# A change to a kernel

A Trainium2 kernel in raw Bass. Each change is traced through the code before it is run; then its result is given, and at the end why.

## The inputs

From the reference program:

~~~python
kernel_name = 'mk_perceiver_d1_seqx_r4_670a15'
~~~

The reference program's inputs, by name, type and shape:

~~~text
x: float32 [4, 256, 256]
ctx_1024: float32 [4, 4096, 256]
L0_xattn_w1_w: float32 [256, 256]
L0_xattn_w1_b: float32 [256]
L0_xattn_w2_w: float32 [256, 512]
L0_xattn_w2_b: float32 [256]
L0_attn_q_w: float32 [256, 256]
L0_attn_q_b: float32 [256]
L0_attn_k_w: float32 [256, 256]
L0_attn_k_b: float32 [256]
L0_attn_v_w: float32 [256, 256]
L0_attn_v_b: float32 [256]
L0_attn_o_w: float32 [256, 256]
L0_attn_o_b: float32 [256]
L0_ffn_gate_w: float32 [8, 256]
L0_ffn_wg: float32 [8, 1024, 256]
L0_ffn_wu: float32 [8, 1024, 256]
L0_ffn_wd: float32 [8, 256, 1024]
~~~

## The kernel

This version passes the check below. Parts that the changes do not touch are left out, as marked.

~~~python
import concourse.bass as bass
from concourse import mybir
from contextlib import ExitStack
F32 = mybir.dt.float32
F32R = mybir.dt.float32r
I32 = mybir.dt.int32
BF16 = mybir.dt.bfloat16
ALU = mybir.AluOpType
ACT = mybir.ActivationFunctionType
X_AXIS = mybir.AxisListType.X
P = 128
BATCH, NTOK, D = 4, 256, 256
KEYS = 4096
TOK = BATCH * NTOK
TILES = TOK // P
TPB = NTOK // P
DUOS = TILES // 2
DC = D // P
KT = KEYS // P
BANK = 512
TPG = BANK // P
CHUNKS = KEYS // BANK
PIECES = KEYS // BANK
PAIR = 2
# ... lines 25 to 40 stand in the diff
NMAT = 3
MATGROUPS = MAT // BANK
SLOT_TILES = (TOK * TOPK + E * (P - 1)) // P
SLOTS = SLOT_TILES * P
SPARE = P // 2
# ... lines 46 to 55 stand in the diff
AHEAD = 4
EPS = 1e-5
LOWEST = -3.0e38
MASKED = -1.0e30
FIRST = 1
EPB = E // BATCH
PPB = EPB * NMAT
STEPS = MAT // BANK
KPI = 2
IPK = IC // KPI
def perceiver(nc, x, ctx, w1_w, w1_b, w2_w, w2_b, q_w, q_b, k_w, k_b, v_w, v_b, o_w, o_b,
              gate_w, wg, wu, wd, out):
    stack = ExitStack()
    with stack:
        def sb(name, cols, dt=F32):
            return stack.enter_context(nc.sbuf_tensor(name, [P, cols], dt))
        def sem(name):
            return stack.enter_context(nc.semaphore(name))
        up_dram = nc.dram_tensor("turned_up", [E, D, 2 * INNER], F32).ap()
        down_dram = nc.dram_tensor("turned_down", [E, P, MAT], F32).ap()
        x3_dram = nc.dram_tensor("normed_rows", [TOK + SPARE, D], F32).ap()
        y_dram = nc.dram_tensor("results_by_token", [RESULTS + P, D], F32).ap()
        region_a = sb("region_a", 2 * KT * D)
        region_s = sb("region_s", TPB * KEYS)
        region_w = sb("region_w", 4 * MAT)
        def cut(region, widths):
            at, parts = 0, []
            for w in widths:
                parts.append(region[:, at:at + w])
                at += w
            assert at <= region.shape[1], (at, region.shape)
            return parts
        ctx_sb = [region_a[:, n * KT * D:(n + 1) * KT * D].rearrange("p (t d) -> p t d", t=KT) for n in range(2)]
        scores = [region_s[:, n * KEYS:(n + 1) * KEYS] for n in range(TPB)]
        w_nat0, w_nat1, w_turn0, w_turn1 = cut(region_w, [MAT] * 4)
        w_nat, w_turn = [w_nat0, w_nat1], [w_turn0, w_turn1]
        xn_f, xnT_f, w1T_f, w1_nat, w2_nat, q_nat, k_nat, v_nat, o_nat = cut(
            region_s, [TILES * D, DC * TOK, DC * D, DC * D, DC * 2 * D, DC * D, DC * D, DC * D, DC * D])
# ... lines 94 to 106 stand in the diff
        x3n_f, x3nT_f, place_row_f, place_tile_f = cut(region_s, [TILES * D, DC * TOK, PICKS * P, PICKS * 2 * SLOT_TILES])
        x3n = x3n_f.rearrange("p (t d) -> p t d", t=TILES)
        place_row = place_row_f.rearrange("p (i r) -> p i r", i=PICKS)
        place_tile = place_tile_f.rearrange("p (i v j) -> p i v j", i=PICKS, v=2)
        x3nT = x3nT_f.rearrange("p (c n) -> p c n", c=DC)
        hid = [x3nT_f[:, n * INNER:(n + 1) * INNER] for n in range(2)]
        *xg, hidT0, hidT1, yt0, yt1, silu0, silu1 = cut(region_w, [D] * AHEAD + [INNER] * 2 + [D] * 2 + [INNER] * 2)
        hidT, yt, silu = [hidT0, hidT1], [yt0, yt1], [silu0, silu1]
        y_f = region_a[:, 0:2 * TILES * D]
        y_of = y_f.rearrange("p (t k d) -> p t k d", k=TOPK, t=TILES)
        xr_t = sb("residual", TILES * D)
# ... lines 118 to 120 left out
        def two_parts(name, cols):
            return [stack.enter_context(nc.sbuf_tensor(f"{name}_{part}", [P, cols], F32R)) for part in ("high", "low")]
# ... lines 123 to 125 left out
        val_hi, val_lo = [t[:, 0:2 * DC * BANK].rearrange("p (r k d) -> p r k d", r=4, k=PAIR) for t in wide_parts]
        bf_hi, bf_lo = [t[:, 2 * DC * BANK:].rearrange("p (n c k) -> p n c k", n=2, c=DC) for t in wide_parts]
# ... lines 128 to 130 left out
        w2T = sb("w2T", 2 * DC * D)[:, :].rearrange("p (c n) -> p c n", c=2 * DC)
        qwT = sb("qwT", DC * D)[:, :].rearrange("p (c n) -> p c n", c=DC)
        kwT = sb("kwT", DC * D)[:, :].rearrange("p (c n) -> p c n", c=DC)
        vwT = sb("vwT", DC * D)[:, :].rearrange("p (c n) -> p c n", c=DC)
        owT = sb("owT", DC * D)[:, :].rearrange("p (c n) -> p c n", c=DC)
        gwT = sb("gwT", DC * E)[:, :].rearrange("p (c e) -> p c e", c=DC)
# ... lines 137 to 145 stand in the diff
        ones = sb("ones", P)
        b1c = sb("b1_cols", DC)
        qbc = sb("qb_cols", DC)
        kbc = sb("kb_cols", DC)
        b2r = sb("b2_rows", D)
        vbc = sb("vb_cols", DC)
        obr = sb("ob_rows", D)
# ... lines 153 to 165 left out
        x2nT = bfT
        hmax, hsum, hinv = [sb(name, len(UNITS) * HPC)[:, :].rearrange("p (u h) -> p u h", u=len(UNITS))
# ... lines 168 to 170 left out
        lo = sb("logits", TILES * E)[:, :].rearrange("p (t e) -> p t e", t=TILES)
# ... lines 172 to 189 left out
        before = sb("chosen_before", TILES * E)[:, :].rearrange("p (t e) -> p t e", t=TILES)
# ... lines 191 to 194 left out
        first = sb("first_tile", E)
# ... lines 196 to 199 left out
        psum = stack.enter_context(nc.psum_tensor("psum", [P, 8 * BANK], F32))
        bank = [psum[:, n * BANK:(n + 1) * BANK] for n in range(8)]
        consts = sem("consts")
        pool_step = sem("pool_step")
# ... lines 204 to 207 left out
        ctx_loaded = [[sem(f"ctx_loaded{n}_{q}") for q in range(4)] for n in range(2)]
# ... lines 209 to 223 left out
        fused_done, x1_ready = sem("fused_done"), sem("x1_ready")
        proj_done, proj_out = sem("proj_done"), sem("proj_out")
        rstd_ready, x2_turned, x2T_ready, biased = sem("rstd_ready"), sem("x2_turned"), sem("x2T_ready"), sem("biased")
        zeroed = sem("zeroed")
        masks_ready, sides_ready = sem("masks_ready"), sem("sides_ready")
        local_done, row_max, less_max, local_exp = sem("local_done"), sem("row_max"), sem("less_max"), sem("local_exp")
        row_sum, inv_ready, normed = sem("row_sum"), sem("inv_ready"), sem("normed")
        local_turned, localT_ready, localpv_done = sem("local_turned"), sem("localT_ready"), sem("localpv_done")
# ... lines 232 to 248 left out
        y_stored = [sem(f"y_stored{n}") for n in range(2)]
        y_loaded = [sem(f"y_loaded{n}") for n in range(TILES)]
        paused = sem("paused")
        out_ready, out_stored = sem("out_ready"), sem("out_stored")
# ... lines 253 to 273 stand in the diff
                 (k_nat.rearrange("p (c n) -> p c n", c=DC), k_w.rearrange("(c p) n -> p c n", p=P)),
                 (v_nat.rearrange("p (c n) -> p c n", c=DC), v_w.rearrange("(c p) n -> p c n", p=P)),
                 (o_nat.rearrange("p (c n) -> p c n", c=DC), o_w.rearrange("(c p) n -> p c n", p=P))]
        biases = [(obr[:, :], o_b.rearrange("(a n) -> a n", a=1).broadcast_to([P, D]))]
        for c in range(DC):
            biases.append((gwT[:, c, :], gate_w[:, c * P:(c + 1) * P].rearrange("e p -> p e")))
        biases += [(cols[:, :], b.rearrange("(c p) -> p c", p=P)) for cols, b in ((qbc, q_b), (kbc, k_b), (vbc, v_b))]
# ... lines 281 to 283 left out
        def _(sp):
# ... lines 285 to 307 left out
            def store_piece(b, k):
# ... lines 309 to 311 left out
                for a in range(QUADS):
                    rows = w_turn[k % 2][a * QUAD:(a + 1) * QUAD, :]
# ... lines 314 to 321 left out
            sp.wait_ge(consts, 1)
            sp.dma_start(x3_dram[TOK:TOK + SPARE, :], zeros[0:SPARE, 0:D]).then_inc(zero_stored, 16)
# ... lines 324 to 344 left out
            def load_up(j):
                n = j % 2
                rows = expert_of(up_dram, j)
# ... lines 348 to 350 left out
            def load_down(j):
                n = j % 2
                rows = expert_of(down_dram, j)
                if j >= 2:
                    sp.wait_ge(y_done, j - 1)
                sp.dma_start(w_down[n], rows.rearrange("a p n -> p (a n)")).then_inc(down_loaded[n], 16)
            sp.wait_ge(local_done, len(WORK))
# ... lines 358 to 379 left out
        def _(pool):
            for room in rooms:
                pool.sem_inc(room, FIRST)
            nc.gpsimd.memset(zeros, 0.0).then_inc(consts, 1)
            nc.gpsimd.iota(spare_row[:, :], pattern=[[0, 1]], base=RESULTS, channel_multiplier=1,
                           allow_small_or_imprecise_dtypes=True).then_inc(consts, 1)
            nc.gpsimd.iota(row_numbers[:, :], pattern=[[1, P]], base=0, channel_multiplier=0,
                           allow_small_or_imprecise_dtypes=True).then_inc(consts, 1)
            nc.gpsimd.iota(way_base[:, :].rearrange("p (n t) -> p n t", n=TOPK), pattern=[[1, TOPK], [P * TOPK, TILES]], base=-RESULTS,
                           channel_multiplier=TOPK, allow_small_or_imprecise_dtypes=True).then_inc(consts, 1)
            nc.gpsimd.memset(eps_c[:, :], EPS).then_inc(consts, 1)
            nc.gpsimd.memset(ones[:, :], 1.0).then_inc(consts, 1)
            nc.gpsimd.memset(ident[:, :], 0.0).then_inc(pool_step, 1)
            nc.gpsimd.memset(mask[0][:, :], 0.0).then_inc(pool_step, 1)
            nc.gpsimd.memset(mask[1][:, :], 0.0).then_inc(pool_step, 1)
            nc.gpsimd.memset(head_rows[:, :], 1.0).then_inc(pool_step, 1)
            nc.gpsimd.memset(lower_i, 1.0).then_inc(pool_step, 1)
            pool.wait_ge(pool_step, 5)
            nc.gpsimd.affine_select(out=ident[:, :], in_=ident[:, :], compare_op=ALU.not_equal, fill=1.0, base=0,
                                    pattern=[[-1, P]], channel_multiplier=1).then_inc(consts, 1)
            nc.gpsimd.affine_select(out=earlier[:, :], in_=ones[:, :], compare_op=ALU.is_gt, fill=0.0, base=0,
                                    pattern=[[1, P]], channel_multiplier=-1).then_inc(consts, 1)
            nc.gpsimd.affine_select(out=lower_i, in_=lower_i, compare_op=ALU.is_gt, fill=0.0, base=0,
                                    pattern=[[1, E], [-1, E]], channel_multiplier=0).then_inc(consts, 1)
            nc.gpsimd.iota(steps[:, :], pattern=[[P, E]], base=0, channel_multiplier=0,
                           allow_small_or_imprecise_dtypes=True).then_inc(pool_step, 1)
            pool.wait_ge(pool_step, 6)
            nc.gpsimd.memset(steps[:, 0:1], -1.0).then_inc(consts, 1)
            nc.gpsimd.iota(tileno[:, :], pattern=[[1, SLOT_TILES]], base=0, channel_multiplier=0,
# ... lines 409 to 428 stand in the diff
            def rows_normed(b):
                pool.wait_ge(rstd_ready, b + 1)
                for t in range(TPB):
                    at = b * TPB + t
                    nc.gpsimd.tensor_scalar(x2n[:, t, :], xr[:, at, :], mv[:, at, 0:1], rstd[:, at:at + 1],
                                            ALU.subtract, ALU.mult).then_inc(xn_ready, 1)
                if b == 0:
                    pool.wait_ge(biases_loaded, 16 * len(biases))
                part = xr[:, b * TPB:(b + 1) * TPB, :]
                pool.wait_ge(xn_ready, TILES + (b + 1) * TPB)
                nc.gpsimd.tensor_tensor(part, part, obr[:, :].rearrange("p (a d) -> p a d", a=1).broadcast_to([P, TPB, D]),
                                        ALU.add).then_inc(biased, 1)
            pool.wait_ge(setup_act, 11)
            queries_high_part(0)
            for b in range(BATCH):
                n = b % 2
                highs = PAIRS - len(HIGH_ACT)
# ... lines 446 to 452 stand in the diff
                        for q in range(4):
                            pool.wait_ge(ctx_loaded[n][q], (b // 2) * 16 + 16)
                    elif g >= 4:
                        pool.wait_ge(pv_done, b * PAIRS + g - 3 + FIRST)
                    if g == 0 or g >= 4:
                        nc.gpsimd.tensor_tensor(pool_pause[:, g:g + 1], zeros[:, 0:1], zeros[:, 0:1], ALU.add)
                    if g in HIGH_ACT:
                        pool.wait_ge(val_high_act, b * len(HIGH_ACT) + HIGH_ACT.index(g) + 1)
                    else:
                        nc.gpsimd.tensor_copy(val_hi[:, g % 4], ctx_sb[n][:, g * PAIR:(g + 1) * PAIR, :]).then_inc(val_high, 1)
                        pool.wait_ge(val_high, b * highs + g + 1 - sum(h < g for h in HIGH_ACT))
                    nc.gpsimd.tensor_tensor(val_lo[:, g % 4], ctx_sb[n][:, g * PAIR:(g + 1) * PAIR, :], val_hi[:, g % 4].bitcast(F32),
                                            ALU.subtract).then_inc(val_ready, 1)
# ... lines 466 to 477 stand in the diff
                n = j % AHEAD
                if j >= AHEAD:
                    pool.wait_ge(xgT_ready, j - AHEAD + 1)
                pool.indirect_dma_start(
                    out=xg[n], out_offset=None,
                    in_=x3_dram, in_offset=bass.IndirectOffsetOnAxis(ap=token[:, j:j + 1], axis=0)).then_inc(xg_loaded[n], 16)
            def store_results(j):
# ... lines 485 to 489 left out
                nc.gpsimd.tensor_tensor(pool_pause[:, 0:1], zeros[:, 0:1], zeros[:, 0:1], ALU.add).then_inc(paused, 1)
# ... lines 491 to 503 left out
        def _(act):
# ... lines 505 to 508 left out
            def turned_norm(k, dst, banks, done, at, out):
                deviation(k, 0)
                for s in range(DUOS):
                    if s + 1 < DUOS:
                        deviation(k, s + 1)
                    act.wait_ge(done, at + s)
                    copy(dst[:, :, 2 * s * P:(2 * s + 2) * P], bank[banks[s]].rearrange("p (c n) -> p c n", c=DC)).then_inc(out, 1)
            def copy(dst, src):
                return nc.scalar.activation(dst, src, ACT.Copy)
            act.wait_ge(consts, N_CONST)
            nc.scalar.activation(act_pause[:, :], zeros[:, 0:1], ACT.Sqrt)
            turned_norm(0, xnT, range(3, 7), setup_done, 1, setup_act)
            for s, dst in enumerate((w1T, w2T[:, 0:DC, :], w2T[:, DC:2 * DC, :])):
                act.wait_ge(setup_done, DUOS + s + 1)
                copy(dst, bank[s].rearrange("p (c n) -> p c n", c=DC)).then_inc(setup_act, 1)
            act.wait_ge(b1_loaded, 16)
            nc.scalar.activation(b1c[:, :], b1c[:, :], ACT.Copy, scale=float(D) ** -0.5).then_inc(b1_scaled, 1)
# ... lines 526 to 538 left out
            for i in range(BATCH // 2):
                for n in range(2):
                    b = i * 2 + n
                    def ctx_out(ch):
                        for c in range(DC):
                            act.wait_ge(ctx_turned, b * (CHUNKS * DC) + (ch * DC + c + 1))
                            if c == 0 and ch < 2:
                                act.wait_ge(pv_done, b * PAIRS + FIRST)
                            elif c == 0:
                                act.wait_ge(scores_done, b * (CHUNKS * TPB) + (ch - 1) * TPB + FIRST)
                            copy(ctxT_hi[:, ch % 2, c, :], bank[4 * (ch % 2) + c]).then_inc(ctxT_high, 1)
                    def probs(k, t):
                        if k == 0:
                            act.wait_ge(max_ready, b * TPB + t + 1)
                        part = scores[t][:, k * (KEYS // PIECES):(k + 1) * (KEYS // PIECES)]
                        nc.scalar.activation(part, part, ACT.Exp, bias=nmax[:, t:t + 1],
                                             accum_out=lpart[:, t, k:k + 1]).then_inc(exp_done, 1)
                    def values_high(g):
                        if g < 4:
                            act.wait_ge(scores_done, b * (TPB * CHUNKS) + TPB * CHUNKS + FIRST)
                        else:
                            act.wait_ge(pv_done, b * PAIRS + g - 3 + FIRST)
                        copy(val_hi[:, g % 4], ctx_sb[n][:, g * PAIR:(g + 1) * PAIR, :]).then_inc(val_high_act, 1)
# ... lines 562 to 572 left out
                    for g in range(PAIRS):
                        act.wait_ge(probs_turned, b * PAIRS + g + 1 + FIRST)
                        act.wait_ge(pv_done, b * PAIRS + max(g - 1, 0) + FIRST)
                        copy(pT_hi[:, g % 2], probs_bank(g).rearrange("p (k n) -> p k n", k=PAIR)).then_inc(probsT_high, 1)
# ... lines 577 to 583 left out
            def project_out(b, f):
                act.wait_ge(proj_done, b * len(FILLS) + f + 1)
                cols = slice(b * NTOK, (b + 1) * NTOK)
                for c in range(DC):
                    part = bank[7][:, c * NTOK:(c + 1) * NTOK]
                    if f == 0:
                        last = nc.scalar.activation(qT[:, c, cols], part, ACT.Identity, bias=qbc[:, c:c + 1])
                    elif f == 1:
                        for a in range(SIDES):
# ... lines 593 to 609 stand in the diff
            def local_out(n):
                b, u = WORK[n]
                t, hc = UNITS[u]
                act.wait_ge(localpv_done, n + 1)
                nc.scalar.activation(headsT[:, hc, b * NTOK + t * P:b * NTOK + (t + 1) * P], bank[6][:, 0:P], ACT.Identity,
                                     bias=vbc[:, hc:hc + 1]).then_inc(heads_ready, 1)
            local_softmax(0)
# ... lines 617 to 623 stand in the diff
                local_out(n)
                if n + LOOK < len(WORK):
                    local_softmax(n + LOOK)
                if n == LAST_ROOT:
                    deviation(1, BATCH - 1)
                    nc.scalar.activation(act_pause[:, :], zeros[:, 0:1], ACT.Exp)
                if n == LAST_TURN:
                    rows_turned(BATCH - 1)
                if n in FILL_AT:
                    project_out(*FILL_AT[n])
            turned_norm(2, x3nT, range(DUOS), p3_done, 1, p3_act)
            act.wait_ge(lm_ready, 1)
            nc.scalar.activation(ex, ex, ACT.Exp).then_inc(gate_exp, 1)
# ... lines 637 to 639 left out
            def high(n, g):
                copy(w_hi[:, g % 3], group_of(n, g)).then_inc(high_ready, 1)
            def tile_step(j):
# ... lines 643 to 647 left out
                nc.scalar.activation(silu[n][:, 0:BANK], bank[0], ACT.Silu).then_inc(silu_ready, 1)
                act.wait_ge(g_done, j * 2 + 2)
                nc.scalar.activation(silu[n][:, BANK:INNER], bank[1], ACT.Silu).then_inc(silu_ready, 1)
# ... lines 651 to 657 left out
            def tile_hidT(j, n):
                for half in range(2):
                    act.wait_ge(hid_turned, j * 2 + half + 1)
                    copy(hidT[n][:, half * BANK:(half + 1) * BANK], bank[4 + half]).then_inc(hidT_ready, 1)
# ... lines 662 to 668 left out
        def _(dve):
# ... lines 670 to 674 left out
            def statistics(k, s):
                two = range(2 * s, 2 * s + 2)
                for t in two:
                    last = nc.vector.bn_stats(bn[:, t, :], xr[:, t, :])
                then(last)
                for t in two:
                    last = nc.vector.bn_aggr(mv[:, t, :], bn[:, t, :])
                last.then_inc(var_ready, 1)
            def normalise(k, s, dst):
# ... lines 684 to 686 left out
                for t in range(2 * s, 2 * s + 2):
                    nc.vector.tensor_scalar(dst[:, t, :], xr[:, t, :], mv[:, t, 0:1], rstd[:, t:t + 1],
                                            ALU.subtract, ALU.mult).then_inc(xn_ready, 1)
# ... lines 690 to 701 left out
            for s in range(4):
                dve.wait_ge(setup_done, 12 + s)
                part = xr[:, 2 * s:2 * s + 2, :]
# ... lines 705 to 707 left out
                nc.vector.tensor_tensor(part, part, b2r[:, :].rearrange("p (a d) -> p a d", a=1).broadcast_to([P, 2, D]),
                                        ALU.add).then_inc(setup_dve, 1)
            def key_sides():
                dve.wait_ge(biases_loaded, 16 * len(biases))
                then(nc.vector.tensor_reduce(side[:, :], head_rows[:, :].rearrange("p (j a) -> p a j", a=SIDES), axis=X_AXIS, op=ALU.add))
                for a in range(SIDES):
                    for c in range(DC):
                        nc.vector.tensor_tensor(kb_side[a][:, c:c + 1], kbc[:, c:c + 1], side[:, a:a + 1], ALU.mult).then_inc(sides_ready, 1)
                dve.wait_ge(sides_ready, SIDES * DC)
            def first_queries():
                dve.wait_ge(proj_done, 1)
                for c in range(DC):
                    last = nc.vector.tensor_scalar(qT[:, c, 0:NTOK], bank[2][:, c * NTOK:(c + 1) * NTOK], qbc[:, c:c + 1], None, ALU.add)
                last.then_inc(proj_out, 1)
            def first_keys():
                dve.wait_ge(proj_done, 2)
                for a in range(SIDES):
                    for c in range(DC):
# ... lines 726 to 750 stand in the diff
                for n in range(2):
                    b = i * 2 + n
                    def ctx_low(b, ch):
                        for c in range(DC):
# ... lines 755 to 757 left out
                    def queries_low(i):
                        for m in range(2):
                            dve.wait_ge(queries_high, i * 2 + m + 1)
                            nc.vector.tensor_tensor(bf_lo[:, m], bfT[:, :, (2 * i + m) * NTOK:(2 * i + m + 1) * NTOK],
# ... lines 762 to 765 left out
                    dve.wait_ge(probs_turned, b * PAIRS + FIRST)
                    def turn_weights(s):
                        k, part = s // STEPS, s % STEPS
                        at = b * PPB + k
                        if part == 0:
                            dve.wait_ge(w_loaded[at % 2], 16 * 2 * (at // 2 + 1))
                            dve.wait_ge(w_stored[at % 2], 16 * QUADS * (at // 2) + FIRST)
                        if k % NMAT < 2:
                            rows = w_nat[k % 2].rearrange("p (q b r) -> p b q r", b=STEPS * 2, r=QUAD)[:, 2 * part:2 * part + 2]
                            turned = w_turn[k % 2].rearrange("p (b q r) -> p b q r", b=STEPS * 2, r=QUAD)[:, 2 * part:2 * part + 2]
                        else:
                            rows = w_nat[k % 2].rearrange("p (c q j r) -> p q j c r", c=DC, q=STEPS, r=QUAD)[:, part]
                            turned = w_turn[k % 2].rearrange("p (q j c r) -> p q j c r", c=DC, q=STEPS, r=QUAD)[:, part]
                        nc.vector.transpose(turned, rows).then_inc(w_turned, 1)
                    for ch in range(CHUNKS):
                        if ch + 1 < CHUNKS:
                            ctx_low(b, ch + 1)
                        for t in range(TPB):
                            dve.wait_ge(scores_done, b * (CHUNKS * TPB) + (ch * TPB + t + 1) + FIRST)
                            nc.vector.tensor_scalar(scores[t][:, ch * BANK:(ch + 1) * BANK], bank[2 + t], 1.0, LOWEST, ALU.mult, ALU.max,
                                                    accum_out=cmax[:, t, ch:ch + 1]).then_inc(scores_out, 1)
                            if ch == CHUNKS - 1:
                                dve.wait_ge(scores_out, b * (CHUNKS * TPB) + ch * TPB + t + 1 + FIRST)
                                nc.vector.tensor_reduce(nmax[:, t:t + 1], cmax[:, t, :], axis=X_AXIS, op=ALU.max, negate=True).then_inc(max_ready, 1)
# ... lines 790 to 800 left out
                    if b == BATCH - 1:
                        first_queries()
                    for g in range(PAIRS):
                        probs_low(g)
                        if b == 1 and g == 2:
                            key_sides()
# ... lines 807 to 813 stand in the diff
                            queries_low((b + 1) // 2)
                    dve.wait_ge(exp_done, b * (TPB * PIECES) + TPB * PIECES)
                    then(nc.vector.tensor_reduce(lsum[:, :], lpart, axis=X_AXIS, op=ALU.add))
                    then(nc.vector.reciprocal(linv[:, :], lsum[:, :]))
                    dve.wait_ge(pv_done, b * PAIRS + PAIRS + FIRST)
                    for c in range(DC):
                        last = nc.vector.tensor_copy(oT[:, c, :], bank[6 + c][:, 0:NTOK])
                    last.then_inc(oT_ready, 1)
                    if b + 1 < BATCH:
                        ctx_low(b + 1, 0)
                    else:
                        local_max(0)
                    dve.wait_ge(fused_done, b + 1)
                    for t in range(TPB):
                        part = xr[:, b * TPB + t, :]
# ... lines 829 to 836 stand in the diff
            for n in range(len(WORK)):
                if n + 1 < len(WORK):
# ... lines 839 to 844 stand in the diff
            for n in range(2):
                dve.wait_ge(w_stored[n], 16 * QUADS * E * NMAT // 2 + FIRST)
            def output(s):
                dve.wait_ge(p2c_done, s + 1)
                part = xr[:, 2 * s:2 * s + 2, :]
                then(nc.vector.tensor_tensor(part, part, bank[s].rearrange("p (t d) -> p t d", t=2), ALU.add))
            layer_norm(2, x3n, output)
            dve.wait_ge(p3_done, 5)
            then(nc.vector.tensor_copy(lo, bank[4][:, 0:TILES * E].rearrange("p (t e) -> p t e", t=TILES)))
# ... lines 854 to 856 left out
            nc.vector.tensor_tensor(ex, lo, over_e(lmax[:, :]), ALU.subtract).then_inc(lm_ready, 1)
# ... lines 858 to 866 left out
            nc.vector.tensor_scalar(chosen, place, float(TOPK) - 0.5, None, ALU.is_lt).then_inc(chosen_ready, 1)
# ... lines 868 to 872 left out
            nc.vector.tensor_reduce(csum[:, :], chosen.rearrange("p t e -> p e t"), axis=X_AXIS, op=ALU.add).then_inc(sums_ready, 1)
# ... lines 874 to 928 left out
            def tile_hid(j, n):
                for half in range(2):
                    dve.wait_ge(silu_ready, j * 2 + half + 1)
                    dve.wait_ge(u_done, j * 2 + half + 1)
                    cols = slice(half * BANK, (half + 1) * BANK)
# ... lines 934 to 964 left out
        def _(pe):
            def turn(dst, src):
                return nc.tensor.transpose(dst, src, ident[0:src.shape[0], 0:src.shape[0]])
# ... lines 968 to 973 left out
            pe.wait_ge(consts, 1)
            for _ in range(WARM):
                nc.tensor.matmul(bank[7][:, 0:D], zeros[:, 0:P], zeros[:, 0:D], start=True, stop=True)
            pe.wait_ge(consts, N_CONST)
# ... lines 978 to 985 left out
            for s, (nat, width, f0, loaded) in enumerate(((w1_nat, D, 0, w1_loaded), (w2_nat, 2 * D, 0, w2_loaded), (w2_nat, 2 * D, DC, w2_loaded))):
                pe.wait_ge(loaded, 16)
                turn_weight(nat, width, f0, s).then_inc(setup_done, 1)
# ... lines 989 to 1003 left out
            for s, nat in enumerate((q_nat, k_nat, v_nat, o_nat)):
                if s >= 2:
                    pe.wait_ge(setup_dve, s - 1)
                turn_weight(nat, D, 0, (2, 7, 3, 4)[s]).then_inc(setup_done, 1)
            pe.wait_ge(setup_act, 15)
            pe.wait_ge(setup_dve, 4)
            def rows_turn(b):
                pe.wait_ge(xn_ready, TILES + (b + 1) * TPB)
                for c in range(DC):
                    for t in range(TPB):
                        last = turn(bank[7][:, (c * TPB + t) * P:(c * TPB + t + 1) * P], x2n[:, t, c * P:(c + 1) * P])
                last.then_inc(x2_turned, 1)
            def project(b, f, out):
# ... lines 1017 to 1023 stand in the diff
                        last = nc.tensor.matmul(out[:, h * NTOK:(h + 1) * NTOK], rows, w, start=c == 0, stop=c == DC - 1)
                last.then_inc(proj_done, 1)
            def local_score(n):
                b, u = WORK[n]
# ... lines 1028 to 1041 stand in the diff
                    b = i * 2 + n
                    def turn_ctx(b, ch):
                        if ch % 2 == 0:
                            pe.wait_ge(ctx_loaded[b % 2][ch // 2], (b // 2) * 16 + 16)
                        for c in range(DC):
                            if ch < 2:
                                pe.wait_ge(probsT_ready, b * PAIRS + FIRST)
                            else:
                                pe.wait_ge(ctxT_ready, b * (CHUNKS * DC) + (ch - 2) * DC + c + 1)
                            for k in range(TPG):
                                last = turn(bank[4 * (ch % 2) + c][:, k * P:(k + 1) * P], ctx_sb[b % 2][:, ch * TPG + k, c * P:(c + 1) * P])
                            last.then_inc(ctx_turned, 1)
                    def score(ch):
                        if ch == 0:
                            pe.wait_ge(queries_ready, b + 1)
                        for t in range(TPB):
                            pe.wait_ge(scores_out, b * (TPB * CHUNKS) + max(ch - 1, 0) * TPB + (t + 1 if ch else 0) + FIRST)
# ... lines 1059 to 1073 left out
                    def turn_probs(g):
                        if g % 2 == 0:
                            pe.wait_ge(exp_done, b * (TPB * PIECES) + (g // 2 + 1) * TPB)
                        if g >= 4:
                            pe.wait_ge(probsT_ready, b * PAIRS + g - 3 + FIRST)
                        for k in range(PAIR):
                            for t in range(TPB):
                                at = k * NTOK + t * P
                                last = turn(probs_bank(g)[:, at:at + P], scores[t][:, (g * PAIR + k) * P:(g * PAIR + k + 1) * P])
                        last.then_inc(probs_turned, 1)
                    def weigh(g):
                        pe.wait_ge(val_ready, b * PAIRS + g + 1)
                        pe.wait_ge(probsT_ready, b * PAIRS + g + 1 + FIRST)
                        if g == 0:
                            pe.wait_ge(x1_ready, b + FIRST)
# ... lines 1089 to 1099 left out
                    if b == BATCH - 1:
                        pe.wait_ge(x2T_ready, 1)
                        pe.wait_ge(scores_out, (b + 1) * (TPB * CHUNKS) - 1 + FIRST)
                        project(0, 0, bank[2])
                    turn_probs(0)
                    turn_probs(1)
                    if b == BATCH - 1:
                        pe.wait_ge(scores_out, (b + 1) * (TPB * CHUNKS) + FIRST)
                        project(0, 1, bank[3])
                    for g in range(PAIRS):
                        weigh(g)
# ... lines 1111 to 1116 stand in the diff
                    else:
                        pe.wait_ge(masks_ready, 1 + TPB)
                        pe.wait_ge(proj_out, len(FILLS))
                        local_score(0)
                    pe.wait_ge(oT_ready, b + 1)
                    for t in range(TPB):
                        for c in range(DC):
                            last = nc.tensor.matmul(bank[6][:, t * D:(t + 1) * D], oT[:, c, t * P:(t + 1) * P], w2T[:, DC + c, :],
# ... lines 1125 to 1139 stand in the diff
                t, hc = UNITS[u]
                if n > 0:
# ... lines 1142 to 1155 stand in the diff
                if (b, f) != (1, 0):
                    pe.wait_ge(proj_out, b * len(FILLS) + f)
                project(b, f, bank[7])
# ... lines 1159 to 1167 stand in the diff
                local_turn(n, 1)
                if n + LOOK < len(WORK):
                    if WORK[n + LOOK][1] == 0:
                        pe.wait_ge(proj_out, WORK[n + LOOK][0] * len(FILLS) + 2)
                    local_score(n + LOOK)
                local_weigh(n)
                if n == LAST_TURN:
                    pe.wait_ge(proj_out, (BATCH - 1) * len(FILLS))
                    rows_turn(BATCH - 1)
                if n in FILL_AT:
                    project_next(*FILL_AT[n])
            pe.wait_ge(heads_ready, len(WORK))
# ... lines 1180 to 1217 left out
            def turn_hid(j, n):
# ... lines 1219 to 1221 left out
                for half in range(2):
                    for k in range(TPG):
                        at = (half * TPG + k) * P
                        last = turn(bank[4 + half][:, k * P:(k + 1) * P], hid[n][:, at:at + P])
                    last.then_inc(hid_turned, 1)
            def tile_up(j, n):
                for g in range(2 * DC):
# ... lines 1229 to 1235 left out
                    for c in range(DC):
                        cols = slice(c * P, (c + 1) * P)
                        parts = ((xgT_lo, w_hi), (xgT_hi, w_lo), (xgT_hi, w_hi))
# ... lines 1239 to 1244 left out
            def tile_down(j, n):
# ... lines 1246 to 1248 left out
                for ic in range(IC):
                    if ic % TPG == 0:
                        pe.wait_ge(hidT_ready, j * 2 + ic // TPG + 1)
                    rows = w_down[n].rearrange("p (a k q c r) -> p q k c a r", a=QUADS, k=KPI, q=QUADS, c=DC)[:, ic // KPI, ic % KPI]
# ... lines 1253 to 1285 left out
~~~

## The check

Each version is built for the chip and then run in the instruction-level simulator with its race detector on. The run must end, and the outputs must be finite and agree with the reference within bounds. A version can fail by a data race, a semaphore race, a deadlock, NaN or inf, wrong values, a read of memory that it has not written, or a refusal by the build. The simulator fills memory that was never written with NaN and refuses most reads of bytes that still belong to an earlier tile. The race detector takes semaphore waits and drains, with what follows from them, as order. Queue order serves between TensorE's matmuls and transposes, except in the row-tile case below; on another engine it does not order a compute instruction's write after an earlier compute instruction's read, whatever the distance. It also counts as data races, when nothing orders them, two engines on one PSUM bank and 32-partition quadrant, reads included; two matmuls from different row tiles of one tiling mode into one bank and quadrant; and two Pool instructions in which different Q7 cores both read or both write the same 16 partitions, the cores being counted from each operand's start partition. A wait on an engine's compute instruction covers its earlier compute instructions. Most reads of SBUF or PSUM bytes last written under another tensor's name are refused, padding included.

## Change 1, to the kernel above

~~~diff
--- before.py
+++ after.py
@@ -25,16 +25,16 @@
 PAIRS = KT // PAIR
 HEADS, DH, WIN = 16, 16, 64
 HPC = P // DH
-SEEN = [P, P + WIN]
 KEY0 = [0, P - WIN]
+STRIPS = 3
 UNITS = [(t, hc) for t in range(2) for hc in range(DC)]
 QUAD = 32
 QUADS = P // QUAD
 SIDES = 2
-GROUPS = [SIDES * (t + 1) for t, _ in UNITS]
+GROUPS = SIDES
 WORK = [(b, u) for b in range(BATCH) for u in range(len(UNITS))]
 LOOK = 3
-GROUP0 = [sum(GROUPS[v] for _, v in WORK[:n]) for n in range(len(WORK) + 1)]
+GROUP0 = [GROUPS * n for n in range(len(WORK) + 1)]
 E, INNER, TOPK = 8, 1024, 2
 IC = INNER // P
 MAT = D * INNER // P
@@ -46,10 +46,10 @@
 PICKS = TOPK * TILES
 RESULTS = TOK * TOPK
 WARM = 8
-KEPT = TPB * HEADS * QUAD
-FILLS = ["q", "k", "v"]
-LAST_ROOT, LAST_NORM, LAST_TURN = 1, 3, 5
-FILL_AT = {1: (2, 0), 2: (2, 1), 3: (2, 2), 6: (3, 0), 7: (3, 1), 8: (3, 2)}
+KEPT = STRIPS * HEADS * QUAD
+FILLS = ["queries", "keys", "values", "shifted values"]
+LAST_ROOT, LAST_NORM, LAST_TURN = 1, 3, 6
+FILL_AT = {0: (1, 2), 1: (1, 3), 2: (2, 0), 3: (2, 1), 4: (2, 2), 5: (2, 3), 7: (3, 0), 8: (3, 1), 9: (3, 2), 10: (3, 3)}
 HIGH_ACT = [1, 5, 9, 13]
 LATE = 7
 EARLY = [1, 3]
@@ -94,13 +94,13 @@
         xn = xn_f.rearrange("p (t d) -> p t d", t=TILES)
         xnT = xnT_f.rearrange("p (c n) -> p c n", c=DC)
         w1T = w1T_f.rearrange("p (c n) -> p c n", c=DC)
-        qT_f, k_side_f, v_wide_f, sl0, sl1, sl2, sl3 = cut(region_a, [DC * TOK, SIDES * DC * TOK, TILES * HEADS * QUAD] + [HPC * P] * 2 + [HPC * NTOK] * 2)
+        qT_f, k_side_f, v_wide_f, sl0, sl1, sl2, sl3 = cut(region_a, [DC * TOK, SIDES * DC * TOK, BATCH * KEPT] + [HPC * P] * 4)
         qT = qT_f.rearrange("p (c n) -> p c n", c=DC)
         k_side = k_side_f.rearrange("p (a c n) -> p a c n", a=SIDES, c=DC)
         local = [s.rearrange("p (h k) -> p h k", h=HPC) for s in (sl0, sl1, sl2, sl3)]
         _, pT_f, _, headsT_f = cut(region_s, [TILES * D, 4 * BANK, DC * TOK, DC * TOK])
         pT = pT_f.rearrange("p (r k n) -> p r k n", r=4, k=TPG)
-        v_wide = v_wide_f.rearrange("p (t h n) -> p t h n", t=TILES, h=HEADS)
+        v_wide = v_wide_f.rearrange("p (t h n) -> p t h n", t=BATCH * STRIPS, h=HEADS)
         headsT = headsT_f.rearrange("p (c n) -> p c n", c=DC)
         w_up = [region_a[:, n * 2 * MAT:(n + 1) * 2 * MAT] for n in range(2)]
         w_down = [region_a[:, (4 + n) * MAT:(5 + n) * MAT] for n in range(2)]
@@ -137,9 +137,9 @@
         ident = sb("ident", P)
         zeros = sb("zeros", D + 1)[:, :]
         row_numbers, spare_row, way_base = sb("row_numbers", P), sb("spare_row", 1), sb("way_base", PICKS)
-        mask = [sb(f"mask{t}", SEEN[t]) for t in range(TPB)]
+        mask = [sb(f"mask{t}", P) for t in range(TPB)]
         ident_b = sb("ident_bf16", P, BF16)
-        mask_b = [sb(f"mask{t}_bf16", SIDES * SEEN[t], BF16) for t in range(TPB)]
+        mask_b = [sb(f"mask{t}_bf16", SIDES * P, BF16) for t in range(TPB)]
         head_rows = sb("head_rows", HPC)
         side = sb("side_rows", SIDES)
         earlier = sb("earlier", P)
@@ -253,21 +253,17 @@
         rooms = [pv_done, scores_done, probs_turned, *w_stored, probsT_ready, scores_out, x1_ready]
         def probs_bank(g):
             return bank[(0, 1, 4, 5)[g % 4]]
-        def seen_scores(u):
-            t = UNITS[u][0]
-            return psum[:, 0:QUADS * BANK].rearrange("p (j n) -> p j n", j=QUADS)[:, :, 0:SIDES * SEEN[t]].rearrange(
+        def seen_scores():
+            return psum[:, 0:QUADS * BANK].rearrange("p (j n) -> p j n", j=QUADS)[:, :, 0:SIDES * P].rearrange(
                 "p j (a k) -> p j a k", a=SIDES)
-        def seen_local(u):
-            t = UNITS[u][0]
-            return local[u][:, :, KEY0[t]:KEY0[t] + SEEN[t]]
-        def values_of(b, a):
-            return v_wide[:, b * TPB:(b + 1) * TPB, a::SIDES, a * DH:(a + 1) * DH]
+        def values_of(b, a, strips):
+            return v_wide[:, b * STRIPS:(b + 1) * STRIPS][:, strips, a::SIDES, a * DH:(a + 1) * DH]
         def values_from(part, a):
-            return part.rearrange("p (t h d) -> p t h d", t=TPB, d=DH)[:, :, a::SIDES, :]
+            return part.rearrange("p (t h d) -> p t h d", h=HEADS, d=DH)[:, :, a::SIDES, :]
         def by_quad(part):
             return part.rearrange("p (j a) k -> p j a k", a=SIDES)
-        def over_keys(cols, u):
-            return cols.rearrange("p (h a) -> p h a", a=1).broadcast_to([P, HPC, SEEN[UNITS[u][0]]])
+        def over_keys(cols):
+            return cols.rearrange("p (h a) -> p h a", a=1).broadcast_to([P, HPC, P])
         small = [(w1_nat.rearrange("p (c n) -> p c n", c=DC), w1_w.rearrange("(c p) n -> p c n", p=P)),
                  (w2_nat.rearrange("p (c n) -> p c n", c=DC), w2_w.rearrange("(c p) n -> p c n", p=P)),
                  (q_nat.rearrange("p (c n) -> p c n", c=DC), q_w.rearrange("(c p) n -> p c n", p=P)),
@@ -409,20 +405,22 @@
                            allow_small_or_imprecise_dtypes=True).then_inc(consts, 1)
             for t in range(TPB):
                 nc.gpsimd.affine_select(out=mask[t][:, :], in_=mask[t][:, :], compare_op=ALU.is_ge, fill=MASKED, base=t * P - KEY0[t],
-                                        pattern=[[-1, SEEN[t]]], channel_multiplier=1).then_inc(pool_step, 1)
+                                        pattern=[[-1, P]], channel_multiplier=1).then_inc(pool_step, 1)
             nc.gpsimd.affine_select(out=head_rows[:, :], in_=head_rows[:, :], compare_op=ALU.is_ge, fill=0.0, base=0,
                                     pattern=[[-DH, HPC]], channel_multiplier=1).then_inc(pool_step, 1)
             pool.wait_ge(pool_step, 9)
             for t in range(TPB):
                 nc.gpsimd.affine_select(out=mask[t][:, :], in_=mask[t][:, :], compare_op=ALU.is_ge, fill=MASKED, base=WIN - t * P + KEY0[t],
-                                        pattern=[[1, SEEN[t]]], channel_multiplier=-1).then_inc(consts, 1)
+                                        pattern=[[1, P]], channel_multiplier=-1).then_inc(consts, 1)
             nc.gpsimd.affine_select(out=head_rows[:, :], in_=head_rows[:, :], compare_op=ALU.is_ge, fill=0.0, base=DH - 1,
                                     pattern=[[DH, HPC]], channel_multiplier=-1).then_inc(consts, 1)
             pool.wait_ge(consts, N_CONST)
+            nc.gpsimd.tensor_copy(mask[1][WIN:P, :], mask[0][WIN:P, :]).then_inc(pool_step, 1)
+            pool.wait_ge(pool_step, 10)
             nc.gpsimd.tensor_copy(ident_b[:, :], ident[:, :]).then_inc(masks_ready, 1)
             for t in range(TPB):
                 nc.gpsimd.tensor_copy(mask_b[t][:, :].rearrange("p (a k) -> p a k", a=SIDES),
-                                      mask[t][:, :].rearrange("p (a k) -> p a k", a=1).broadcast_to([P, SIDES, SEEN[t]])).then_inc(masks_ready, 1)
+                                      mask[t][:, :].rearrange("p (a k) -> p a k", a=1).broadcast_to([P, SIDES, P])).then_inc(masks_ready, 1)
             def queries_high_part(i):
                 for m in range(2):
                     nc.gpsimd.tensor_copy(bf_hi[:, m], bfT[:, :, (2 * i + m) * NTOK:(2 * i + m + 1) * NTOK]).then_inc(queries_high, 1)
@@ -446,7 +444,7 @@
                 if b > 0:
                     rows_normed(b - 1)
                 if b == BATCH - 1:
-                    nc.gpsimd.memset(v_wide_f[:, 0:2 * KEPT], 0.0).then_inc(zeroed, 1)
+                    nc.gpsimd.memset(v_wide_f[:, 0:KEPT], 0.0).then_inc(zeroed, 1)
                 for g in range(PAIRS):
                     if g == 0:
                         pool.wait_ge(scores_done, b * (TPB * CHUNKS) + TPB * CHUNKS + FIRST)
@@ -466,12 +464,10 @@
                     if n == 1 and b + 1 < BATCH and g == LATE:
                         queries_high_part((b + 1) // 2)
             pool.wait_ge(pv_done, BATCH * PAIRS + FIRST)
-            for hc in range(DC):
-                nc.gpsimd.memset(local[DC + hc][:, :, 0:KEY0[1]], 0.0).then_inc(zeroed, 1)
-            nc.gpsimd.memset(v_wide_f[:, 2 * KEPT:], 0.0).then_inc(zeroed, 1)
+            nc.gpsimd.memset(v_wide_f[:, KEPT:], 0.0).then_inc(zeroed, 1)
             for n, (b, u) in enumerate(WORK):
                 pool.wait_ge(inv_ready, n + 1)
-                nc.gpsimd.tensor_tensor(seen_local(u), seen_local(u), over_keys(hinv[:, u, :], u), ALU.mult).then_inc(normed, 1)
+                nc.gpsimd.tensor_tensor(local[u], local[u], over_keys(hinv[:, u, :]), ALU.mult).then_inc(normed, 1)
                 if n == LAST_NORM:
                     rows_normed(BATCH - 1)
             def gather_rows(j):
@@ -593,17 +589,17 @@
                             last = nc.scalar.activation(k_side[:, a, c, cols], part, ACT.Identity, bias=kb_side[a][:, c:c + 1],
                                                         scale=side[:, a:a + 1])
                     else:
-                        if c == 0:
-                            act.wait_ge(zeroed, 1 if b < 2 else 2 + DC)
-                        last = copy(values_of(b, c), values_from(bank[7], c))
+                        act.wait_ge(zeroed, 2)
+                        strips, width = ((slice(0, STRIPS, 2), BANK), (slice(1, 2), D))[f - 2]
+                        last = copy(values_of(b, c, strips), values_from(bank[7][:, 0:width], c))
                 last.then_inc(proj_out, 1)
             def local_softmax(n):
                 b, u = WORK[n]
                 act.wait_ge(less_max, n + 1)
-                nc.scalar.activation(seen_local(u), seen_local(u), ACT.Exp, scale=float(DH) ** -0.5).then_inc(local_exp, 1)
+                nc.scalar.activation(local[u], local[u], ACT.Exp, scale=float(DH) ** -0.5).then_inc(local_exp, 1)
             def local_evict(n):
                 b, u = WORK[n]
-                for g in range(GROUPS[u]):
+                for g in range(GROUPS):
                     at = GROUP0[n] + g
                     act.wait_ge(local_turned, at + 1)
                     copy(pT[:, at % 4], bank[4 + at % 2].rearrange("p (k n) -> p k n", k=TPG)).then_inc(localT_ready, 1)
@@ -617,7 +613,6 @@
             project_out(1, 0)
             local_softmax(1)
             project_out(1, 1)
-            project_out(1, 2)
             local_softmax(2)
             for n in range(len(WORK)):
                 local_evict(n)
@@ -726,25 +721,26 @@
                         last = nc.vector.tensor_scalar(k_side[:, a, c, 0:NTOK], bank[3][:, c * NTOK:(c + 1) * NTOK], kbc[:, c:c + 1], side[:, a:a + 1],
                                                        ALU.add, ALU.mult)
                 last.then_inc(proj_out, 1)
-            def first_values():
-                dve.wait_ge(proj_done, 3)
+            def first_values(f):
+                dve.wait_ge(proj_done, f + 1)
                 dve.wait_ge(zeroed, 1)
+                strips, out = ((slice(0, STRIPS, 2), bank[2]), (slice(1, 2), bank[3][:, 0:D]))[f - 2]
                 for a in range(SIDES):
-                    last = nc.vector.tensor_copy(values_of(0, a), values_from(bank[2], a))
+                    last = nc.vector.tensor_copy(values_of(0, a, strips), values_from(out, a))
                 last.then_inc(proj_out, 1)
             def local_max(n):
                 b, u = WORK[n]
                 dve.wait_ge(local_done, n + 1)
-                nc.vector.tensor_reduce(hmax[:, u, :], seen_scores(u), axis=X_AXIS, op=ALU.max).then_inc(row_max, 1)
+                nc.vector.tensor_reduce(hmax[:, u, :], seen_scores(), axis=X_AXIS, op=ALU.max).then_inc(row_max, 1)
                 if n >= len(UNITS):
                     dve.wait_ge(local_turned, GROUP0[n - len(UNITS) + 1])
                 dve.wait_ge(row_max, n + 1)
-                nc.vector.tensor_tensor(by_quad(seen_local(u)), seen_scores(u), by_quad(over_keys(hmax[:, u, :], u)),
+                nc.vector.tensor_tensor(by_quad(local[u]), seen_scores(), by_quad(over_keys(hmax[:, u, :])),
                                         ALU.subtract).then_inc(less_max, 1)
             def local_sum(n):
                 b, u = WORK[n]
                 dve.wait_ge(local_exp, n + 1)
-                nc.vector.tensor_reduce(hsum[:, u, :], seen_local(u), axis=X_AXIS, op=ALU.add).then_inc(row_sum, 1)
+                nc.vector.tensor_reduce(hsum[:, u, :], local[u], axis=X_AXIS, op=ALU.add).then_inc(row_sum, 1)
                 dve.wait_ge(row_sum, n + 1)
                 nc.vector.reciprocal(hinv[:, u, :], hsum[:, u, :]).then_inc(inv_ready, 1)
             for i in range(BATCH // 2):
@@ -807,7 +803,9 @@
                         if b == BATCH - 1 and g == 0:
                             first_keys()
                         if b == BATCH - 1 and g == 2:
-                            first_values()
+                            first_values(2)
+                        if b == BATCH - 1 and g == 4:
+                            first_values(3)
                         if early + g < PPB * STEPS:
                             turn_weights(early + g)
                         if n == 1 and b + 1 < BATCH and g == LATE + 2:
@@ -829,8 +827,9 @@
                         last = nc.vector.scalar_tensor_tensor(out=part, in0=bank[6][:, t * D:(t + 1) * D], scalar=linv[:, t:t + 1], in1=part,
                                                               op0=ALU.mult, op1=ALU.add)
                     last.then_inc(x1_ready, 1)
-                    dve.wait_ge(x1_ready, b + 1 + FIRST)
-                    statistics(1, b)
+                    if b + 1 < BATCH:
+                        dve.wait_ge(x1_ready, b + 1 + FIRST)
+                        statistics(1, b)
             local_max(1)
             local_sum(0)
             local_max(2)
@@ -839,6 +838,8 @@
                     local_sum(n + 1)
                 if n + LOOK < len(WORK):
                     local_max(n + LOOK)
+                if n == 0:
+                    statistics(1, BATCH - 1)
                 if n == LAST_ROOT + 1:
                     root_inverse(BATCH - 1)
             dve.wait_ge(biased, BATCH)
@@ -1017,7 +1018,11 @@
                 cols = slice(b * NTOK, (b + 1) * NTOK)
                 for h in range(2):
                     for c in range(DC):
-                        if f < 2:
+                        if f == 3:
+                            if h == 1:
+                                continue
+                            rows, w = x2nT[:, c, b * NTOK + WIN:b * NTOK + WIN + P], vwT[:, c, :]
+                        elif f < 2:
                             rows, w = (qwT, kwT)[f][:, c, h * P:(h + 1) * P], x2nT[:, c, cols]
                         else:
                             rows, w = x2nT[:, c, b * NTOK + h * P:b * NTOK + (h + 1) * P], vwT[:, c, :]
@@ -1028,14 +1033,19 @@
                 t, hc = UNITS[u]
                 if n > 0:
                     pe.wait_ge(less_max, n)
-                wide = SIDES * SEEN[t]
                 for j in range(QUADS):
-                    nc.tensor.matmul(bank[j][:, 0:wide], ident_b[:, :], mask_b[t][:, :], start=True, stop=False)
-                first = b * NTOK + KEY0[t]
+                    nc.tensor.matmul(bank[j][:, 0:SIDES * P], ident_b[:, :], mask_b[t][:, :], start=True, stop=False)
+                first = b * NTOK + t * P
                 for j in range(QUADS):
                     quad = slice(j * QUAD, (j + 1) * QUAD)
-                    last = nc.tensor.matmul(bank[j][:, 0:wide], qT[quad, hc, b * NTOK + t * P:b * NTOK + (t + 1) * P],
-                                            k_side[quad, :, hc, first:first + SEEN[t]], start=False, stop=True)
+                    if t == 0:
+                        last = nc.tensor.matmul(bank[j][:, 0:SIDES * P], qT[quad, hc, first:first + P],
+                                                k_side[quad, :, hc, first:first + P], start=False, stop=True)
+                    else:
+                        for i in range(P // WIN):
+                            at = first + i * WIN
+                            last = nc.tensor.matmul(bank[j][i * WIN:(i + 1) * WIN, 0:SIDES * P], qT[quad, hc, at:at + WIN],
+                                                    k_side[quad, :, hc, at - WIN:at + WIN], start=False, stop=True)
                 last.then_inc(local_done, 1)
             for i in range(BATCH // 2):
                 for n in range(2):
@@ -1111,6 +1121,9 @@
                         if b == BATCH - 1 and g == 0:
                             pe.wait_ge(proj_out, 1)
                             project(0, 2, bank[2])
+                        if b == BATCH - 1 and g == 2:
+                            pe.wait_ge(proj_out, 2)
+                            project(0, 3, bank[3])
                     if b + 1 < BATCH:
                         turn_ctx(b + 1, 0)
                         turn_ctx(b + 1, 1)
@@ -1125,15 +1138,14 @@
                                                     start=c == 0, stop=c == DC - 1)
                     last.then_inc(fused_done, 1)
             def blocks(u, g):
-                kt, a = g // SIDES, g % SIDES
-                return [(k, SIDES * k + a, kt) for k in range(TPG)]
+                return [(k, SIDES * k + g) for k in range(TPG)]
             def local_turn(n, g):
                 b, u = WORK[n]
                 at = GROUP0[n] + g
                 if at > 1:
                     pe.wait_ge(localT_ready, at - 1)
-                for k, h, kt in blocks(u, g):
-                    last = turn(bank[4 + at % 2][:, k * P:(k + 1) * P], local[u][:, h, kt * P:(kt + 1) * P])
+                for k, h in blocks(u, g):
+                    last = turn(bank[4 + at % 2][:, k * P:(k + 1) * P], local[u][:, h, :])
                 last.then_inc(local_turned, 1)
             def local_weigh(n):
                 b, u = WORK[n]
@@ -1142,14 +1154,13 @@
                     pe.wait_ge(heads_ready, n)
                 else:
                     pe.wait_ge(x1_ready, BATCH + FIRST)
-                for g in range(GROUPS[u]):
-                    at = GROUP0[n] + g
-                    pe.wait_ge(localT_ready, at + 1)
-                    for k, h, kt in blocks(u, g):
-                        last = nc.tensor.matmul(bank[6][k * QUAD:(k + 1) * QUAD, 0:P], v_wide[:, b * TPB + kt, hc * HPC + h, :],
-                                                pT[:, at % 4, k, :], start=g == 0, stop=g == GROUPS[u] - 1)
-                    if g + 2 < GROUPS[u]:
-                        local_turn(n, g + 2)
+                for strip, lo, hi in ([(0, 0, P)] if t == 0 else [(1, 0, WIN), (2, WIN, P)]):
+                    for g in range(GROUPS):
+                        at = GROUP0[n] + g
+                        pe.wait_ge(localT_ready, at + 1)
+                        for k, h in blocks(u, g):
+                            last = nc.tensor.matmul(bank[6][k * QUAD:(k + 1) * QUAD, lo:hi], v_wide[:, b * STRIPS + strip, hc * HPC + h, :],
+                                                    pT[:, at % 4, k, lo:hi], start=g == 0, stop=g == GROUPS - 1)
                 last.then_inc(localpv_done, 1)
             def project_next(b, f):
                 pe.wait_ge(x2T_ready, b + 1)
@@ -1159,9 +1170,7 @@
             project_next(1, 0)
             local_score(1)
             project_next(1, 1)
-            project_next(1, 2)
             local_score(2)
-            pe.wait_ge(zeroed, 2 + DC)
             for n in range(len(WORK)):
                 pe.wait_ge(normed, n + 1)
                 local_turn(n, 0)
~~~

### Trace

1. Hunks in order.
   - Constants: `SEEN` goes, `STRIPS = 3`, `GROUPS = 2`, `GROUP0[n] = 2n`, `KEPT = 3*16*32 = 1536`, four `FILLS`, new `FILL_AT`, `LAST_TURN = 6`.
   - `region_a` is recut; `v_wide` has 12 strips and `local` is 8x128 for every unit.
   - Masks are 128 wide. The views `seen_scores`, `values_of`, `values_from`, `over_keys` change.
   - Pool: a copy into `mask[1][64:128]` with `pool_step` 10, smaller early memset, padding memsets removed, `local[u]` multiplied whole.
   - Act: values go out in two fills, `zeroed` 2, `project_out(1, 2)` leaves the prologue.
   - DVE: `first_values(2)` and `(3)`, `local[u]` views, `statistics(1, 3)` moves to n == 0 and loses its x1 wait.
   - PE: fill 3, split scores, `project(0, 3, bank[3])`, two groups, split weighing, the `zeroed` wait removed.

2. Space. qT 2048 + k_side 4096 + v_wide 4·1536 = 6144 + four locals of 1024 = 16384 columns. `region_a` is 2·32·256 = 16384, so the assertion in `cut` holds exactly. v_wide covers 6144..12288, the locals 12288..16384.

3. Is the early memset safe? It covers 6144..7680, inside context buffer 0 (0..8192), and is a subset of the former 6144..8192. The rest, 7680..12288, follows `pool.wait_ge(pv_done, BATCH * PAIRS + FIRST)`. Batch 0 uses strips 0 to 2, exactly the first 1536 columns, so `first_values` needing only `zeroed` 1 is right.

4. Mask values. For t=1 the affine conditions are 64+p-k >= 0 and k-p >= 0. Rows 0..63 are queries 128+p against keys 64+k, so the distance 64+p-k lies in 0..64. Rows 64..127 now face keys 128+k, distance p-k, which is `mask[0]`'s rule for those rows. The copy takes exactly those.

5. Could the Pool copy race? Its operands start at partition 64, so its cores are counted from there and differ from those of a full-height instruction. Before it stands the wait on all of `consts`; after it `pool.wait_ge(pool_step, 10)`, and the count was 9 (5+1+3). Both sides are ordered.

6. Scores for t=1, b=0: `first = 128`. i=0 has queries 128..191, keys 64..191, output partitions 0..63; i=1 has 192..255, keys 128..255, partitions 64..127. K is 32 and M is 64, starting on 64-aligned column tiles. Can row tiles collide in a bank? Bank j receives only row tile j, plus the full-height mask matmul. That mask matmul set the bits on all four quadrants, so `start=False` adds, as the Trainium skill's PSUM page describes. 256 fp32 columns fit a bank.

7. Weighing for t=1: strip 1 holds positions 64..191 and feeds columns 0:64; strip 2 holds 128..255 and feeds 64:128. Does the second `start` spoil the first half? Strip 1 has finished both groups; the PSUM page states that the flag clears bits over the bank and quadrant, not data. Columns 64:128 then overwrite and add. The first half stays complete.

8. Values. f=2 writes 512 columns, positions 0..127 and 128..255, to strips `slice(0, 3, 2)`; shapes [P,2,8,16] agree. f=3 skips h=1 and writes 256 columns from positions 64..191 to strip 1; shapes [P,1,8,16] agree.

9. First fills. PE projects (0,2) to bank 2 after `proj_out` 1, and (0,3) to bank 3 after `proj_out` 2, which `first_keys` raises at g=0. DVE reads them at g=2 and g=4, waiting `proj_done` 3 and 4. PE issues the fourth after `weigh(2)`, which needs nothing from DVE beyond the pair-2 work. `local_score(0)` waits for `proj_out` 4, freeing banks 2 and 3. The Act's increments begin only at 5, after that wait.

10. Later fills. At n=0 PE waits `proj_out` 6, met in Act's prologue; Act then waits `proj_done` 7. At n=2 the wait is 8, before batch 1's weighing at n=4. At n=6 the wait is 12, met by fill (2,3) at n=5; batch 2 weighs at n=8. At n=9 the score look-ahead waits 14, met at n=8. Is (3,3), output at n=10, seen by `local_weigh(12)`? `heads_ready` 12 comes from `local_out(11)`, later on Act, and that wait covers it.

11. With the PE's `zeroed` wait gone, are the zero halves of v_wide ordered? Batch 0: Pool, `zeroed`, DVE, `proj_out`, PE. Later batches: `act.wait_ge(zeroed, 2)` before the copies whose completion PE reaches as in step 10. The local padding no longer exists; transposes read all 128 written columns.

12. `statistics(1, 3)` reads `xr` that DVE itself wrote, and its direct wait is gone. Is it stale? In between, `local_max(1)` issues a reduction and executes `dve.wait_ge(row_max, 2)`. That reduction follows the `xr` updates, so waiting on it covers them. Act's deviation at n=1 waits for it, `root_inverse` is at n=2, Pool's normalising at n=3, PE's turning at n=6: no cycle.

13. Slot reuse. `local_max(4)` waits `local_turned` 2, both turns of work 0. Turn `at` waits `localT_ready` at-1, so bank 4+at%2 was evicted. pT slot at%4 is rewritten at n after `localpv_done` n, covering the n-2 readers.

14. Expert loads reuse `region_a`: `w_down[1]` is 10240..12288, formerly locals, now v_wide. The first loads' waits are in lines left out; `w_up[1]` and `w_down[0]` already overlapped v_wide, but no printed line settles the new overlap. No fault can be shown there.

15. Forecast: a pass. The riskiest new access is the moved read of `xr` in `statistics(1, BATCH - 1)`, closed by `dve.wait_ge(row_max, n + 1)` in `local_max(1)`; the remaining doubt is the unseen load order of `w_down[1]` and the 32-row by 64-column matmuls.

Verdict before the run: it passes the check (chance of passing: 83 in 100).

### Result

The version passed the check. It also gave the right result on a Trainium2 chip.

## Why change 1 passed

A near version failed with a data race:

~~~text
RaceCondition: Serialization hazard (Pool instruction with Q7 core 0 reading SBUF partitions 64-79 then Pool instruction with Q7 core 4 reading SBUF partitions 64-79): the earlier instruction is Pool instruction #29 and engine Pool is only synchronized with Pool instructions through #28 when the current instruction issues; two Q7 cores both reading, or both writing, the same 16 SBUF partitions at the same time can corrupt data and hang the Pool engine (seen on trn2 hardware). Make the Pool engine wait for the earlier instruction's completion before it issues the current one.
Earlier instruction:
[cut]
~~~

From that version to this one:

~~~diff
--- before.py
+++ after.py
@@ -49,6 +49,6 @@
 KEPT = STRIPS * HEADS * QUAD
 FILLS = ["queries", "keys", "values", "shifted values"]
-LAST_ROOT, LAST_NORM, LAST_TURN = 1, 3, 5
-FILL_AT = {0: (1, 2), 1: (1, 3), 2: (2, 0), 3: (2, 1), 4: (2, 2), 5: (2, 3), 6: (3, 0), 7: (3, 1), 8: (3, 2), 9: (3, 3)}
+LAST_ROOT, LAST_NORM, LAST_TURN = 1, 3, 6
+FILL_AT = {0: (1, 2), 1: (1, 3), 2: (2, 0), 3: (2, 1), 4: (2, 2), 5: (2, 3), 7: (3, 0), 8: (3, 1), 9: (3, 2), 10: (3, 3)}
 HIGH_ACT = [1, 5, 9, 13]
 LATE = 7
@@ -417,6 +417,6 @@
             pool.wait_ge(consts, N_CONST)
             nc.gpsimd.tensor_copy(mask[1][WIN:P, :], mask[0][WIN:P, :]).then_inc(pool_step, 1)
+            pool.wait_ge(pool_step, 10)
             nc.gpsimd.tensor_copy(ident_b[:, :], ident[:, :]).then_inc(masks_ready, 1)
-            pool.wait_ge(pool_step, 10)
             for t in range(TPB):
                 nc.gpsimd.tensor_copy(mask_b[t][:, :].rearrange("p (a k) -> p a k", a=SIDES),
@@ -1155,9 +1155,8 @@
                 else:
                     pe.wait_ge(x1_ready, BATCH + FIRST)
-                for g in range(GROUPS):
-                    at = GROUP0[n] + g
-                    pe.wait_ge(localT_ready, at + 1)
-                    parts = [(0, 0, P)] if t == 0 else [(1, 0, WIN), (2, WIN, P)]
-                    for strip, lo, hi in parts:
+                for strip, lo, hi in ([(0, 0, P)] if t == 0 else [(1, 0, WIN), (2, WIN, P)]):
+                    for g in range(GROUPS):
+                        at = GROUP0[n] + g
+                        pe.wait_ge(localT_ready, at + 1)
                         for k, h in blocks(u, g):
                             last = nc.tensor.matmul(bank[6][k * QUAD:(k + 1) * QUAD, lo:hi], v_wide[:, b * STRIPS + strip, hc * HPC + h, :],
~~~

The easiest place to break it is the new Pool copy `nc.gpsimd.tensor_copy(mask[1][WIN:P, :], mask[0][WIN:P, :])`. Its operands start at partition 64, so core 0 reads partitions 64-79. The next Pool compute instruction copies `ident` to `ident_b` from partition 0, so there core 4 reads 64-79.

The two copies touch different tensors, so no data dependence asks for a wait. The rule, stated by the check and by the message, is that two Q7 cores may not both read, or both write, the same 16 partitions at once. Queue order does not help: the Trainium skill's GPSIMD page says that consecutive Pool instructions are no barrier between cores.

Here `pool.wait_ge(pool_step, 10)` stands directly after the mask copy and closes this. Five memsets, one iota and three selects give 9, so only the copy makes 10. On the other side, `pool.wait_ge(consts, N_CONST)` precedes the copy.

The near version put the `ident_b` copy before the wait on 10. Its message reports core 0 and then core 4 reading 64-79, with Pool synchronized only through #28 when #29 is the earlier instruction. #29 is likely the mask copy, since the message as shown does not name its operands.

The trace in hindsight. The forecast was right. Step 5 decided it: it saw the partition-64 start, the differing cores, and a count of 9 before the wait on 10. Step 15 ranked the moved `xr` read as the riskiest access, though the near version broke at the copy of step 5. Step 14 rested on left-out lines; the printed `sp.wait_ge(local_done, len(WORK))` goes some way, and the pass settles its doubt about `w_down[1]` for this version. The simulator's pass and the right result on the chip also settle the doubt about the 32-row by 64-column matmuls.

To carry over. When a change adds a Pool instruction whose operands start at a partition other than 0, count the Q7 cores for it and for every Pool instruction before or after it that no completion wait or explicit drain orders against it, from each operand's own start partition. Require a completion wait or an explicit drain wherever different cores would both read or both write the same 16 partitions, even if the tensors are unrelated.
